# A change to a kernel

A Trainium2 kernel in raw Bass. Each change is traced through the code before it is run; then its result is given, and at the end why.

## The inputs

From the reference program:

~~~python
kernel_name = 'mk_early_fusion_d2_tok_img1024_r4_b6b0b3'
~~~

The reference program's inputs, by name, type and shape:

~~~text
x: float32 [32, 3, 96, 96]
txt: float32 [32, 32, 256]
L0_tok_ln1_g: float32 [768]
L0_tok_ln1_b: float32 [768]
L0_tok_W_proj: float32 [768, 256]
L0_tok_b_proj: float32 [256]
L0_tok_ln2_g: float32 [256]
L0_tok_ln2_b: float32 [256]
L0_tok_cls_token: float32 [1, 1, 256]
L0_tok_pos_emb: float32 [1, 37, 256]
L0_attn_w_qkv: float32 [256, 768]
L0_attn_w_proj: float32 [256, 256]
L0_attn_b_proj: float32 [256]
L0_ffn_Wr: float32 [256, 8]
L0_ffn_W1: float32 [8, 256, 1024]
L0_ffn_W2: float32 [8, 1024, 256]
L1_attn_weight: float32 [4096, 256]
L1_ffn_clip_x: float32 [1]
L1_ffn_clip_down: float32 [1]
L1_ffn_w_gate: float32 [704, 256]
L1_ffn_w_up: float32 [704, 256]
L1_ffn_w_down: float32 [256, 704]
~~~

## The kernel

This version passes the check below. Parts that the changes do not touch are left out, as marked.

~~~python
from contextlib import ExitStack
import concourse.bass as bass
from concourse import mybir
F32 = mybir.dt.float32
F32R = mybir.dt.float32r
BF16 = mybir.dt.bfloat16
I32 = mybir.dt.int32
U32 = mybir.dt.uint32
ALU = mybir.AluOpType
ACT = mybir.ActivationFunctionType
X = mybir.AxisListType.X
EPS = 1e-5
NB = 32
NPT = 36
NT = 69
D = 256
NH = 16
HD = D // NH
HP = 32
PAIRS = NB // 2
SIDE = 6
PIX = 16
ROWS = 3 * PIX
NE = 8
# ... lines 25 to 39 left out
def tokens(nc, k, ins):
    with ExitStack() as ctx:
        sb = lambda n, s, d=F32: ctx.enter_context(nc.sbuf_tensor(n, s, d))
        used = []
        sem = lambda n: used.append(ctx.enter_context(nc.semaphore(n))) or used[-1]
        img = [sb("img_hi", [128, ROWS, 96]), sb("img_lo", [64, ROWS, 96])]
        size = [128, 64]
        xn = [sb("xn_hi", [128, SIDE, ROWS * PIX]), sb("xn_lo", [64, SIDE, ROWS * PIX])]
# ... lines 48 to 57 left out
        mv = [sb(f"tok_mv{g}", [size[g], SIDE, 2]) for g in range(2)]
        rs = [sb(f"tok_rs{g}", [size[g], SIDE]) for g in range(2)]
# ... lines 60 to 62 left out
        mv2 = sb("tok_mv2", [NPT, NB, 2])
        rs2 = sb("tok_rs2", [NPT, NB])
# ... lines 65 to 75 left out
        s_rs = sem("s_tok_rstd")
        s_xn = sem("s_tok_xn")
# ... lines 78 to 85 left out
        s_rs2 = sem("s_tok_rstd2")
        nmr = sb("tok_nmr", [NPT, NB])
        s_nmr, s_zn, s_zg, s_pos = (sem(f"s_tok_{n}") for n in ("nmr", "zn", "zn_g", "tokens"))
        zero = sb("zero", [92, 6 * D])
# ... lines 90 to 93 left out
        def _(sp):
# ... lines 95 to 103 left out
            for g in range(NE * CAP // (92 * 6)):
                sp.dma_start(rows[g], zero[:]).then_inc(k.s_xd0, 16)
# ... lines 106 to 111 left out
        def _(act):
# ... lines 113 to 124 left out
            for w in range(3):
                for c in range(0, 6, 2):
# ... lines 127 to 130 left out
                    act.activation(xt[w % 2][:, c, :], bk[c % 2][:, 0:384], ACT.Identity,
                                   bias=b1[:, c % 2, c // 2:c // 2 + 1],
                                   scale=g1[:, c % 2, c // 2:c // 2 + 1]).then_inc(s_te[0], 1)
                for e in range(2):
                    act.wait_ge(s_z, 2 * w + e + 1)
                    src = bk[2 + e][:, 0:384].rearrange("p (w h b) -> p w h b", w=2, h=SIDE)
                    for v in range(2):
                        dst = zt[:, e].rearrange("p b (h w) -> p w h b", w=SIDE)[:, 2 * w + v]
                        i = act.activation(dst, src[:, v], ACT.Identity, bias=bp[:, e:e + 1])
                    i.then_inc(s_ze, 1)
            for q in range(NB // 4):
# ... lines 142 to 144 left out
                for j in range(4):
                    b = 4 * q + j
                    i = act.activation(zn[q % 2][:, j, :], bk[2 * (q % 4) + j // 2][0:NPT, D * (j % 2):D * (j % 2) + D],
                                       ACT.Identity, bias=nmr[:, b:b + 1], scale=rs2[:, b:b + 1])
                i.then_inc(s_zn, 1)
        @block.gpsimd
        def _(pool):
            attention_zeros(pool, k)
            pool.memset(zero[:], 0.0).then_inc(s_zero, 1)
            for g in range(2):
                pool.wait_ge(s_mv, g + 1)
                pool.tensor_scalar(rs[g][:], mv[g][:, :, 1], EPS, None, ALU.add).then_inc(s_ve, 1)
                pool.wait_ge(s_ve, g + 1)
                pool.tensor_tensor(rs[g][:], rs[g][:], k.mhalf[0:size[g], 0:SIDE], ALU.pow).then_inc(s_rs, 1)
            def positions(q):
                pool.wait_ge(s_zg, q + 1)
                pool.tensor_tensor(k.H[0:NPT, 4 * q:4 * q + 4, :], zn[q % 2][:],
                                   pos[:].unsqueeze(1).broadcast_to([NPT, 4, D]), ALU.add).then_inc(s_pos, 1)
            for q in range(NB // 4):
                pool.wait_ge(s_mv2, q + 1)
                v = rs2[:, 4 * q:4 * q + 4]
                pool.tensor_scalar(v, mv2[:, 4 * q:4 * q + 4, 1], EPS, None, ALU.add).then_inc(s_ve2, 1)
                pool.wait_ge(s_ve2, q + 1)
                pool.tensor_tensor(v, v, k.mhalf[0:NPT, 0:4], ALU.pow).then_inc(s_rs2, 1)
# ... lines 169 to 173 left out
        def _(dve):
            for g in range(2):
# ... lines 176 to 181 left out
                for w in range(SIDE):
                    i = dve.bn_aggr(mv[g][:, w, :], st[g][:, w].rearrange("p h s -> p (h s)"))
                i.then_inc(s_mv, 1)
            dve.wait_ge(s_row, 80)
            dve.tensor_tensor(cls[:], cls[:], pos0[:], ALU.add).then_inc(s_crow, 1)
            dve.tensor_tensor(pos[:], pos[:], b2[:], ALU.add).then_inc(s_crow, 1)
            dve.wait_ge(s_rs, 2)
            for w in range(SIDE):
                for g in range(2):
                    v = img[g][:, :, PIX * w:PIX * w + PIX]
                    o = xn[g][:, w, :].rearrange("p (r x) -> p r x", x=PIX)
                    i = dve.tensor_scalar(o, v, mv[g][:, w, 0:1], rs[g][:, w:w + 1], ALU.subtract, ALU.mult)
                i.then_inc(s_xn, 1)
            dve.wait_ge(s_col, 48)
            for w in range(3):
                for c in range(1, 6, 2):
# ... lines 198 to 200 left out
                    dve.tensor_scalar(xt[w % 2][:, c, :], bk[c % 2][:, 0:384],
                                      g1[:, c % 2, c // 2:c // 2 + 1], b1[:, c % 2, c // 2:c // 2 + 1],
                                      ALU.mult, ALU.add).then_inc(s_te[1], 1)
            def stats(q):
# ... lines 205 to 210 left out
                for j in range(4):
                    i = dve.bn_aggr(mv2[:, 4 * q + j, :], st2[:, 4 * q + j, :])
                i.then_inc(s_mv2, 1)
            def gain(q):
                dve.wait_ge(s_zn, q + 1)
                z = zn[q % 2][:]
                dve.tensor_tensor(z, z, g2[:].unsqueeze(1).broadcast_to([NPT, 4, D]), ALU.mult).then_inc(s_zg, 1)
            stats(0)
            for q in range(NB // 4):
                if q + 1 < NB // 4:
                    stats(q + 1)
                dve.wait_ge(s_rs2, q + 1)
                v = slice(4 * q, 4 * q + 4)
                dve.scalar_tensor_tensor(nmr[:, v], mv2[:, v, 0], -1.0, rs2[:, v], ALU.mult, ALU.mult).then_inc(s_nmr, 1)
# ... lines 225 to 228 left out
        def _(pe):
            pe.wait_ge(s_w, 16)
            for w in range(3):
                pe.wait_ge(s_xn, 2 * w + 2)
                for c in range(6):
# ... lines 234 to 236 left out
                    for v in range(2):
                        for g in range(2):
                            src = xn[g][:, 2 * w + v, 128 * c:128 * c + 128]
# ... lines 240 to 263 left out
    sb = lambda n, s, d=F32: ctx.enter_context(nc.sbuf_tensor(n, s, d))
# ... lines 265 to 291 left out
def attention(nc, k, ins):
    with ExitStack() as ctx:
        sb = lambda n, s, d=F32: ctx.enter_context(nc.sbuf_tensor(n, s, d))
        used = []
        sem = lambda n: used.append(ctx.enter_context(nc.semaphore(n))) or used[-1]
# ... lines 297 to 300 left out
        mv = two("at_mv", [NT, 2, 2])
        rs = two("at_rs", [NT, 2])
# ... lines 303 to 314 left out
        s_st, s_mv, s_ve, s_rs, s_hn = (sem(f"s_at_{n}") for n in ("stats", "meanvar", "vareps", "rstd", "hn"))
# ... lines 316 to 318 left out
        s_S, s_mx, s_sub, s_exp, s_sum, s_rc, s_nrm = (
            sem(f"s_at_{n}") for n in ("scores", "max", "sub", "exp", "sum", "recip", "norm"))
        s_T, s_te, s_PV, s_xa, s_xd, s_hb = (
            sem(f"s_at_{n}") for n in ("turned", "turned_sb", "pv", "out_by_act", "out_by_dve", "bias"))
# ... lines 323 to 326 left out
        LAST = PAIRS - 1
        HT, Q, K, V, PROJ, BACK = range(6)
        NTH = {HT: 0, K: 1, PROJ: 2, Q: 0, V: 1, BACK: 2}
        def use(i, q, what):
# ... lines 331 to 333 left out
            if isinstance(i, int) and 2 * i + q == LAST:
                return b, 3 * LAST + 1
            if isinstance(i, int) and 2 * i + q == PAIRS:
                return b, 3 * LAST + 2
# ... lines 338 to 344 left out
        def later(i, q, u, d):
            if u + d < 4:
                return i, q, u + d
            if isinstance(i, int) and 2 * i + q == LAST:
# ... lines 349 to 357 left out
        def all_pairs(eng, pair):
# ... lines 359 to 363 left out
            pair(LAST // 2, 0, True, True, False)
            pair(LAST // 2, 1, False, True, False)
        block = ctx.enter_context(nc.Block())
        @block.tensor
        def _(pe):
# ... lines 369 to 479 left out
            project(LAST // 2, 1, use(*end, PROJ))
            back(1, use(*end, PROJ), use(*end, BACK))
        @block.scalar
        def _(act):
# ... lines 484 to 488 left out
            def exps(i, q, u):
                act.wait_ge(s_sub, unit(i, q, u) + 1)
                act.activation(eb[u][:], eb[u][:], ACT.Exp, scale=HD ** -0.5).then_inc(s_exp, 1)
# ... lines 492 to 526 left out
        def _(dve):
            def ln_stats(i, q):
                for j in range(2):
                    x = dve.bn_stats(st[q][:, j, :], k.sample(i * 4 + (2 * q + j)))
# ... lines 531 to 533 left out
                for j in range(2):
                    x = dve.bn_aggr(mv[q][:, j, :], st[q][:, j, :])
                x.then_inc(s_mv, 1)
                dve.wait_ge(s_mv, i * 2 + (q + 1))
                dve.tensor_scalar(rs[q][:], mv[q][:, :, 1], EPS, None, ALU.add).then_inc(s_ve, 1)
            def ln_apply(i, q):
                dve.wait_ge(s_rs, i * 2 + (q + 1))
                for j in range(2):
                    x = dve.tensor_scalar(hn[q][:, j, :], k.sample(i * 4 + (2 * q + j)), mv[q][:, j, 0:1],
                                          rs[q][:, j:j + 1], ALU.subtract, ALU.mult)
                x.then_inc(s_hn, 1)
            def less_max(i, q, u):
# ... lines 546 to 549 left out
                dve.tensor_reduce(m, s, X, ALU.max).then_inc(s_mx, 1)
                dve.wait_ge(s_mx, n + 1)
                e = eb[u][:].rearrange("p (c h t) -> p c h t", c=2, h=4)
                dve.tensor_tensor(e, s, m.unsqueeze(3).broadcast_to([NT, 2, 4, NT]), ALU.subtract).then_inc(s_sub, 1)
            def sums(i, q, u):
                n = unit(i, q, u)
                dve.wait_ge(s_exp, n + 1)
                dve.tensor_reduce(sm[u][:], eb[u][:].rearrange("p (h t) -> p h t", h=8), X,
                                  ALU.add).then_inc(s_sum, 1)
# ... lines 559 to 571 left out
            def add_proj(i, q, u):
                b = filled(dve, u)
                h = k.samples(i * 4 + 2 * q, 2)
                dve.tensor_tensor(h, h, b[0:NT, :], ALU.add).then_inc(s_drained[u[0]], 1)
            def pair(i, q, nxt, prev, ln):
                ni, nq = after(i, q)
                bi, bq = before(i, q)
                for u in range(4):
# ... lines 580 to 591 left out
                    if ln and u == 2:
                        ln_apply(i + 1, q)
            for q in range(2):
                ln_stats(0, q)
                ln_apply(0, q)
# ... lines 597 to 601 left out
            add_proj(LAST // 2, 1, use(PAIRS // 2, 0, BACK))
        @block.gpsimd
        def _(pool):
            def ln_rstd(i, q):
                pool.wait_ge(s_ve, i * 2 + (q + 1))
                pool.tensor_tensor(rs[q][:], rs[q][:], k.mhalf[0:NT, 0:2], ALU.pow).then_inc(s_rs, 1)
            def norm(i, q, u):
                pool.wait_ge(s_rc, unit(i, q, u) + 1)
                e = eb[u][:].rearrange("p (h t) -> p h t", h=8)
                pool.tensor_tensor(e, e, rc[u][:].unsqueeze(2).broadcast_to([NT, 8, NT]),
                                   ALU.mult).then_inc(s_nrm, 1)
            def k_diag(i, q, j, m, u):
                drained(pool, u)
                pool.tensor_tensor(kd[q][:, j, m, :].rearrange("p (h t) -> p h t", h=8),
                                   kT[q][:, m, NT * j:NT * j + NT].unsqueeze(1).broadcast_to([128, 8, NT]),
                                   k.mask[:].unsqueeze(2).broadcast_to([128, 8, NT]), ALU.mult).then_inc(s_kd[j], 1)
            def bias(i, q, u):
                drained(pool, u)
                h = k.samples(i * 4 + 2 * q, 2)
                pool.tensor_tensor(h, h, k.bo[:].rearrange("p j d -> p (j d)"), ALU.add).then_inc(s_hb, 1)
            def pair(i, q, nxt, prev, ln):
                ni, nq = after(i, q)
                for u in range(4):
# ... lines 625 to 636 left out
                    if prev and u == 3:
                        bias(*before(i, q), use(i, q, BACK))
# ... lines 639 to 645 left out
            bias(LAST // 2, 1, use(PAIRS // 2, 0, BACK))
    clear(nc, used)
def route(nc, k, ins):
    G = 4
    with ExitStack() as ctx:
        sb = lambda n, s, d=F32: ctx.enter_context(nc.sbuf_tensor(n, s, d))
        used = []
        sem = lambda n: used.append(ctx.enter_context(nc.semaphore(n))) or used[-1]
# ... lines 654 to 660 left out
        mv = two("rt_mv", [NT, G, 2])
        rs = two("rt_rs", [NT, G])
# ... lines 663 to 677 left out
        s_w, s_c, s_st, s_ve, s_rs, s_x = (sem(f"s_rt_{n}") for n in ("w", "const", "stats", "vareps", "rstd", "x"))
# ... lines 679 to 751 left out
        def _(pool):
            def rstd(i, q):
                pool.wait_ge(s_ve, i * 2 + (q + 1))
                pool.tensor_tensor(rs[q][:], rs[q][:], k.mhalf[0:NT, 0:G], ALU.pow).then_inc(s_rs, 1)
            def scatter(i, q):
                pool.wait_ge(s_sl, i * 2 + (q + 1))
                pool.sem_inc(k.s_hold, 1)
                for j in range(G):
                    pool.indirect_dma_start(out=k.xd[:], out_offset=bass.IndirectOffsetOnAxis(sl[q][:, j:j + 1], 0),
# ... lines 761 to 786 left out
        def _(dve):
            def ln_stats(i, q):
                for j in range(G):
                    x = dve.bn_stats(st[q][:, j, :], k.sample(i * 8 + (4 * q + j)))
# ... lines 791 to 793 left out
                for j in range(G):
                    x = dve.bn_aggr(mv[q][:, j, :], st[q][:, j, :])
                x.then_inc(s_st, 1)
                dve.wait_ge(s_st, i * 4 + (2 * q + 2))
                dve.tensor_scalar(rs[q][:], mv[q][:, :, 1], EPS, None, ALU.add).then_inc(s_ve, 1)
            def ln_apply(i, q):
                dve.wait_ge(s_rs, i * 2 + (q + 1))
                if not (isinstance(i, int) and i == 0):
                    dve.wait_ge(s_sc[q], i * (16 * G))
                for j in range(G):
                    x = dve.tensor_scalar(xm[q][:, j, :], k.sample(i * 8 + (4 * q + j)), mv[q][:, j, 0:1],
                                          rs[q][:, j:j + 1], ALU.subtract, ALU.mult)
                x.then_inc(s_x, 1)
            def route_group(i, q):
# ... lines 808 to 823 left out
                dve.tensor_tensor(dl[q][:], lg[:], b4(m8[:, :, 0]), ALU.subtract).then_inc(s_dl, 1)
# ... lines 825 to 829 left out
                else:
                    step(dve.tensor_tensor(seen[q][:, 0, :], prev[:, G - 1, :], poh[:, G - 1, :], ALU.add))
                for j in range(1, G):
                    x = dve.tensor_tensor(seen[q][:, j, :], seen[q][:, j - 1, :], oh[q][:, j - 1, :], ALU.add)
# ... lines 834 to 837 left out
                step(dve.tensor_tensor(own[:].rearrange("p g e -> p (g e)"),
                                       oh[q][:].rearrange("p g e -> p (g e)"),
                                       bk[4 + q][0:NT, 0:G * NE], ALU.mult))
                step(dve.tensor_reduce(rk[:], own[:], X, ALU.add))
                step(dve.tensor_scalar(kp[:], rk[:], float(CAP), None, ALU.is_lt))
                step(dve.scalar_tensor_tensor(ad[:], ix[:], float(CAP), rk[:], ALU.mult, ALU.add))
                step(dve.tensor_scalar(ad[:], ad[:], float(NE * CAP), None, ALU.subtract))
                step(dve.tensor_tensor(ad[:], ad[:], kp[:], ALU.mult))
                if not (isinstance(i, int) and i == 0):
                    dve.wait_ge(s_sc[q], i * (16 * G))
                x = dve.tensor_scalar(sl[q][:], ad[:], float(NE * CAP), None, ALU.add)
                x.then_inc(s_sl, 1)
                dve.wait_ge(s_sl, i * 2 + (q + 1))
                step(dve.tensor_copy(k.slot[:, bass.ds(i * 8 + 4 * q, G)], sl[q][:]))
                dve.wait_ge(s_e, i * 2 + (q + 1))
                step(dve.tensor_reduce(se[:], dl[q][:], X, ALU.add))
                step(dve.reciprocal(se[:], se[:]))
                step(dve.tensor_tensor(k.gate[:, bass.ds(i * 8 + 4 * q, G)], se[:], kp[:], ALU.mult))
                assert n[0] == STEPS, n[0]
            def groups(i, nxt):
                route_group(i, 0)
                ln_apply(i, 1)
# ... lines 860 to 862 left out
                if nxt:
                    ln_apply(i + 1, 0)
# ... lines 865 to 867 left out
            ln_apply(0, 0)
# ... lines 869 to 875 left out
def expert_weights(sp, k, ins, e, q):
    pick = lambda n: ins[n][bass.ds(e, 1), :, :].rearrange("a r c -> (a r) c")
    sp.dma_start(k.w1[q][:], pick("L0_ffn_W1").rearrange("(c p) f -> p c f", p=128)).then_inc(k.s_w1[q], 16)
    sp.dma_start(k.w2[q][:], pick("L0_ffn_W2").rearrange("(f p) d -> p f d", p=128)).then_inc(k.s_w2[q], 16)
def experts(nc, k, ins):
    R, J = 92, 3
    NF = FF // 128
    with ExitStack() as ctx:
        sb = lambda n, s, d=F32: ctx.enter_context(nc.sbuf_tensor(n, s, d))
        sem = lambda n: ctx.enter_context(nc.semaphore(n))
# ... lines 886 to 900 left out
        LAST = NE // 2 - 1
        xd = k.xd.rearrange("(e j p) d -> e p j d", e=NE, j=J)
        yd = k.yd.rearrange("(e j p) d -> e p j d", e=NE, j=J)
        pick = lambda t, e: t[bass.ds(e, 1)].rearrange("a p j d -> (a p) j d")
# ... lines 905 to 909 left out
        def _(sp):
# ... lines 911 to 927 left out
            store(LAST, 0)
            store(LAST, 1)
# ... lines 930 to 932 left out
        def _(pe):
# ... lines 934 to 981 left out
            with pe.Fori(1, LAST) as i:
                expert(i, 0, True)
                expert(i, 1, True)
            expert(LAST, 0, True)
            expert(LAST, 1, False)
            back(LAST, 1)
# ... lines 988 to 1000 left out
        def _(dve):
# ... lines 1002 to 1005 left out
                dve.wait_ge(s_B, i * 2 + (q + 1))
                if not (isinstance(i, int) and i == 0):
                    dve.wait_ge(s_out[q], i * 16)
                dve.tensor_copy(ye[q][:, 0:2, :].rearrange("p j d -> p (j d)"), bk[6][0:R, :])
                dve.tensor_copy(ye[q][:, 2, :], bk[7][0:R, 0:D]).then_inc(s_ye, 1)
            def expert(i, q, nxt, prev=True):
                n = i * 2 + q
                for f in range(1, NF, 2):
                    dve.wait_ge(s_h, n * NF + f + 1)
                    dve.tensor_scalar(hid[q][:, f, :], bk[3][:, 0:CAP], 0.0, None, ALU.max).then_inc(s_hs[1], 1)
                    if prev and f == 1:
                        outputs(*((i, 0) if q == 1 else (i - 1, 1)))
                if nxt:
                    rows(*((i, 1) if q == 0 else (i + 1, 0)))
            rows(0, 0)
            expert(0, 0, True, False)
            expert(0, 1, True)
            with dve.Fori(1, LAST) as i:
                expert(i, 0, True)
                expert(i, 1, True)
            expert(LAST, 0, True)
            expert(LAST, 1, False)
            outputs(LAST, 1)
def tied_weights(nc, k, ins, pool, wst, s_in, s_hi, s_lo):
    w = ins["L1_attn_weight"].rearrange("(h c p) e -> p h c e", c=2, p=128)
    def load(g):
        pool.dma_start(wst[g % 2][:], w[:, 4 * g:4 * g + 4]).then_inc(s_in[g % 2], 16)
    load(0)
    load(1)
    for g in range(4):
        flat = lambda t: t.rearrange("p h c e -> p (h c e)")
        hi, lo, src = flat(k.wlh[:, 4 * g:4 * g + 4]), flat(k.wll[:, 4 * g:4 * g + 4]), flat(wst[g % 2][:])
        pool.wait_ge(s_in[g % 2], 16 * (g // 2) + 16)
        pool.tensor_copy(hi, src).then_inc(s_hi, 1)
        pool.wait_ge(s_hi, g + 1)
        pool.tensor_tensor(lo, src, hi, ALU.subtract).then_inc(s_lo, 1)
        if g < 2:
            pool.wait_ge(s_lo, g + 1)
            load(g + 2)
    pool.wait_ge(s_lo, 4)
def tied_attention(nc, k, ins):
    with ExitStack() as ctx:
        sb = lambda n, s, d=F32: ctx.enter_context(nc.sbuf_tensor(n, s, d))
        used = []
        sem = lambda n: used.append(ctx.enter_context(nc.semaphore(n))) or used[-1]
        two = lambda n, s, d=F32: [sb(f"{n}{i}", s, d) for i in range(2)]
        four = lambda n, s, d=F32: [sb(f"{n}{i}", s, d) for i in range(4)]
        yg = [two(f"ta_row{p}_", [NT, D]) for p in range(2)]
        sl = two("ta_slot", [NT, 2], U32)
# ... lines 1055 to 1060 stand in the diff
        yT = sb("ta_yT", [128, 2, Q4])
        yd = four("ta_ydiag", [128, HALF])
        eb = four("ta_e", [NT, HALF])
        sm = four("ta_sum", [NT, 8])
        rc = four("ta_rc", [NT, 8])
        ah = two("ta_at_hi", [NT, HALF], F32R)
        al = two("ta_at_lo", [NT, HALF], F32R)
        oh = two("ta_o_hi", [128, 4, 2, Q4], F32R)
        ol = two("ta_o_lo", [128, 4, 2, Q4], F32R)
        wT = sb("ta_wT", [128, 2, Q4])
        s_z, s_sl, s_row, s_st, s_mv, s_ve, s_rs, s_xn = (
            sem(f"s_ta_{n}") for n in ("zeroed", "slot", "row_added", "stats", "mv", "vareps", "rstd", "x"))
        s_yg = [sem(f"s_ta_rows{p}") for p in range(2)]
        s_xh, s_xl, s_F, s_yT = (sem(f"s_ta_{n}") for n in ("xhi", "xlo", "front", "yT"))
        s_yd, s_S, s_exp, s_sum, s_rc, s_nrm, s_T, s_ah, s_al = (
            sem(f"s_ta_{n}") for n in ("ydiag", "scores", "exp", "sum", "recip", "norm", "turned", "at_hi", "at_lo"))
        s_av, s_oh, s_ol = (sem(f"s_ta_{n}") for n in ("av", "o_hi", "o_lo"))
        s_W0 = sem("s_ta_first_half_by_w")
        s_Wg = sem("s_ta_group_by_w")
        s_wT = [sem(f"s_ta_wT{e}") for e in range(2)]
# ... lines 1081 to 1086 stand in the diff
        sc = k.ps[:, 0:2, :]
        tb = k.ps[:, 2:4, :]
        vb = k.ps[:, 4:6, :]
        wb = [k.bank[6], k.bank[7]]
        QUADS = NB // 4
        LAST = QUADS - 1
        zero = lambda n: isinstance(n, int) and n == 0
        def later(Q, u, d):
            if u + d < 8:
                return Q, u + d
            if isinstance(Q, int) and Q == LAST:
                return None
            return Q + 1, u + d - 8
        def unit(Q, u):
            return Q * 8 + u
        def all_quads(eng, quad):
            quad(0, True, True)
            with eng.Fori(1, LAST) as Q:
                quad(Q, False, True)
            quad(LAST, False, False)
        block = ctx.enter_context(nc.Block())
        @block.tensor
        def _(pe):
            def front(Q, p):
                pe.wait_ge(s_xn, Q * 2 + (p + 1))
                for c in range(2):
                    for j in range(2):
                        o = W2T * c + NT * j
                        x = pe.transpose(vb[:, 1, o:o + NT], xn[p][:, j, 128 * c:128 * c + 128],
                                         k.ident[0:NT, 0:NT])
                x.then_inc(s_F, 1)
            def back(Q, p):
                for e in range(2):
                    pe.wait_ge(s_wT[e], Q + 1)
                for j in range(2):
                    for e in range(2):
                        o, t = D * j + 128 * e, NT * (2 * p + j)
                        x = pe.transpose(vb[0:NT, 0, o:o + 128], wT[:, e, t:t + NT], k.ident[:])
                x.then_inc(s_B, 1)
            def scores(Q, u):
                g, p = u // 2, u % 2
                n = unit(Q, u)
                pe.wait_ge(s_yd, n + 1)
                if not zero(n):
                    pe.wait_ge(s_exp, n)
                for j in range(2):
                    t = NT * (2 * p + j)
                    x = pe.matmul(sc[0:NT, j, 0:CW], yT[:, g // 2, t:t + NT],
                                  yd[u % 4][:, CW * j:CW * j + CW], start=True, stop=True)
                x.then_inc(s_S, 1)
            def turn(Q, u):
                n = unit(Q, u)
                pe.wait_ge(s_nrm, n + 1)
                if not zero(n):
# ... lines 1141 to 1145 left out
            def weigh(Q, u, c):
                n, p = unit(Q, u), u % 2
                if not (zero(n) and c == 0):
# ... lines 1149 to 1158 left out
            def times_w(Q, u, part):
# ... lines 1160 to 1162 left out
                if part == 0 and g == 0 and not zero(Q):
# ... lines 1164 to 1174 left out
                    x.then_inc(s_Wg, 1)
                elif part == 1 and g == 3:
                    x.then_inc(s_W0, 1)
            def quad(Q, first, nxt):
                for u in range(8):
                    n = unit(Q, u)
                    w = u >= 2 or not first
                    fr = nxt and u in (5, 6)
                    bk = not first and u in (2, 3)
                    turn(Q, u)
                    n2 = later(Q, u, 2)
                    if n2:
                        scores(*n2)
                    if fr or bk:
                        pe.wait_ge(s_ol, n * 2)
                    if fr:
                        front(Q + 1, u - 5)
                    if bk:
                        back(Q - 1, u - 2)
                    if w:
                        times_w(Q, u, 0)
                    pe.wait_ge(s_al, n + 1)
                    if u < 2:
                        pe.wait_ge(s_xl, Q * 2 + (u + 1))
                    if fr:
                        pe.wait_ge(s_yT, Q * 2 + (u - 2))
                    if bk:
                        pe.wait_ge(s_add, Q * 2 + (u - 3))
                    weigh(Q, u, 0)
                    if w:
                        times_w(Q, u, 1)
                    weigh(Q, u, 1)
            front(0, 0)
            pe.wait_ge(s_yT, 1)
            front(0, 1)
            scores(0, 0)
            scores(0, 1)
            all_quads(pe, quad)
            for u in range(2):
                for part in range(2):
                    times_w(QUADS, u, part)
            back(LAST, 0)
            pe.wait_ge(s_add, 2 * LAST + 1)
            back(LAST, 1)
        @block.scalar
        def _(act):
            def copy(dst, src):
                return act.activation(dst, src, ACT.Copy)
            def turned_tokens(Q, p):
# ... lines 1224 to 1229 stand in the diff
                    act.wait_ge(s_av, Q * 16 + (2 * p - 2))
                copy(xh[:, 2 * p:2 * p + 2, :], xn[p][:]).then_inc(s_xh, 1)
            def exps(Q, u):
                act.wait_ge(s_S, unit(Q, u) + 1)
                act.activation(eb[u % 4][:].rearrange("p (c t) -> p c t", c=2), sc[0:NT, :, 0:CW], ACT.Exp,
                               scale=HD ** -0.5).then_inc(s_exp, 1)
            def turned(Q, u):
                act.wait_ge(s_T, unit(Q, u) + 1)
                copy(ah[u % 2][:].rearrange("p (c t) -> p c t", c=2), tb[0:NT, :, 0:CW]).then_inc(s_ah, 1)
            def values(Q, u, c):
                g, p = u // 2, u % 2
                act.wait_ge(s_av, unit(Q, u) * 2 + (c + 1))
                if c == 0 and p == 0 and not (zero(Q) and g < 2):
                    act.wait_ge(s_Wg, Q * 4 + (g - 1))
                copy(oh[g % 2][:, :, c, W2T * p:W2T * p + W2T].rearrange("p h (j t) -> p j h t", j=2),
                     vb[:, :, 0:CW].rearrange("p j (h t) -> p j h t", h=4)).then_inc(s_oh, 1)
            def product(Q, e):
                act.wait_ge(s_W0 if e == 0 else s_Wg, Q + 1 if e == 0 else Q * 4 + 4)
                copy(wT[:, e, :], wb[e][:, 0:Q4]).then_inc(s_wT[e], 1)
            def quad(Q, first, nxt):
                for u in range(8):
                    turned(Q, u)
                    n2 = later(Q, u, 2)
                    if n2:
                        exps(*n2)
                    if nxt and u in (5, 6):
                        turned_tokens(Q + 1, u - 5)
                    if nxt and u == 7:
                        x_high(Q + 1, 0)
# ... lines 1259 to 1268 stand in the diff
            exps(0, 1)
# ... lines 1270 to 1275 stand in the diff
                dve.wait_ge(s_yg[p], Q * 32 + 32)
                for j in range(2):
                    h = k.sample(Q * 4 + (2 * p + j))
                    x = dve.scalar_tensor_tensor(h, yg[p][j][:], k.gate[:, bass.ds(Q * 4 + (2 * p + j), 1)], h,
                                                 ALU.mult, ALU.add)
                x.then_inc(s_row, 1)
            def ln_stats(Q, p):
                m = Q * 2 + (p + 1)
                dve.wait_ge(s_row, m)
                dve.sem_inc(k.s_hold, 1)
                for j in range(2):
                    x = dve.bn_stats(st[:, j, :], k.sample(Q * 4 + (2 * p + j)))
                x.then_inc(s_st, 1)
                dve.wait_ge(s_st, m)
                dve.sem_inc(k.s_hold, 1)
                for j in range(2):
# ... lines 1292 to 1306 stand in the diff
                dve.tensor_reduce(sm[u % 4][:], eb[u % 4][:].rearrange("p (h t) -> p h t", h=8), X,
                                  ALU.add).then_inc(s_sum, 1)
                dve.wait_ge(s_sum, n + 1)
                dve.reciprocal(rc[u % 4][:], sm[u % 4][:]).then_inc(s_rc, 1)
            def turned(Q, u):
                dve.wait_ge(s_ah, unit(Q, u) + 1)
                r = lambda t: t.rearrange("p (c t) -> p c t", c=2)
                dve.tensor_tensor(r(al[u % 2][:]), tb[0:NT, :, 0:CW], r(ah[u % 2][:]),
                                  ALU.subtract).then_inc(s_al, 1)
            def values(Q, u, c):
                g, p = u // 2, u % 2
                dve.wait_ge(s_oh, unit(Q, u) * 2 + (c + 1))
                r = lambda t: t[g % 2][:, :, c, W2T * p:W2T * p + W2T].rearrange("p h (j t) -> p j h t", j=2)
                dve.tensor_tensor(r(ol), vb[:, :, 0:CW].rearrange("p j (h t) -> p j h t", h=4), r(oh),
                                  ALU.subtract).then_inc(s_ol, 1)
            def add(Q, p):
                dve.wait_ge(s_B, Q * 2 + (p + 1))
                h = k.samples(Q * 4 + 2 * p, 2)
                dve.tensor_tensor(h, h, vb[0:NT, 0, :], ALU.add).then_inc(s_add, 1)
            def next_stats(Q, p):
                m = Q * 2 + (p + 1)
                dve.wait_ge(s_add, m)
                dve.sem_inc(k.s_hold, 1)
                for j in range(2):
                    x = dve.bn_stats(st2[:, j, :], k.sample(Q * 4 + (2 * p + j)))
                x.then_inc(s_st2, 1)
            def next_var(Q, p):
                m = Q * 2 + (p + 1)
                dve.wait_ge(s_st2, m)
                dve.sem_inc(k.s_hold, 1)
                for j in range(2):
# ... lines 1338 to 1355 stand in the diff
                for u in range(8):
                    turned(Q, u)
                    n1 = later(Q, u, 1)
                    if not first and u in (2, 3):
# ... lines 1360 to 1368 stand in the diff
                        ln_stats(Q + 1, (u - 2) // 2)
                    if not first and u in (6, 7):
                        next_max(Q - 1, u - 6)
                    if not first and u in (5, 6):
                        next_stats(Q - 1, u - 5)
                    values(Q, u, 1)
                    if not first and u in (5, 6):
                        next_var(Q - 1, u - 5)
            dve.memset(k.amx[:], 0.0).then_inc(s_z2, 1)
            dve.wait_ge(s_z2, 1)
# ... lines 1379 to 1393 stand in the diff
            def rows(Q, p):
                if not zero(Q):
                    pool.wait_ge(s_row, Q * 2 + (p - 1))
                    pool.sem_inc(k.s_hold, 1)
                pool.tensor_copy(sl[p][:], k.slot[:, bass.ds(Q * 4 + 2 * p, 2)]).then_inc(s_sl, 1)
                pool.wait_ge(s_sl, Q * 2 + (p + 1))
                pool.sem_inc(k.s_hold, 1)
                for j in range(2):
                    pool.indirect_dma_start(out=yg[p][j][:], out_offset=None, in_=k.yd[:],
                                            in_offset=bass.IndirectOffsetOnAxis(sl[p][:, j:j + 1], 0),
                                            bounds_check=NE * CAP - 1, oob_is_err=False).then_inc(s_yg[p], 16)
            def rstd(Q, p):
                pool.wait_ge(s_ve, Q * 2 + (p + 1))
# ... lines 1407 to 1414 stand in the diff
                pool.tensor_tensor(xl[:, v, :], xn[p][:], xh[:, v, :], ALU.subtract).then_inc(s_xl, 1)
            def diagonal(Q, u):
                g, p = u // 2, u % 2
                if u < 2:
                    pool.wait_ge(s_yT, Q * 2 + (u + 1))
                y = yT[:, g // 2, W2T * p:W2T * p + W2T].rearrange("p (j t) -> p j t", j=2)
                mask = k.mask[:, 4 * (g % 2):4 * (g % 2) + 4]
                pool.tensor_tensor(yd[u % 4][:].rearrange("p (j h t) -> p j h t", j=2, h=4),
                                   y.unsqueeze(2).broadcast_to([128, 2, 4, NT]),
                                   mask.unsqueeze(1).unsqueeze(3).broadcast_to([128, 2, 4, NT]),
                                   ALU.mult).then_inc(s_yd, 1)
            def norm(Q, u):
                pool.wait_ge(s_rc, unit(Q, u) + 1)
                e = eb[u % 4][:].rearrange("p (h t) -> p h t", h=8)
                pool.tensor_tensor(e, e, rc[u % 4][:].unsqueeze(2).broadcast_to([NT, 8, NT]),
                                   ALU.mult).then_inc(s_nrm, 1)
            def quad(Q, first, nxt):
                for u in range(8):
                    n1, n3 = later(Q, u, 1), later(Q, u, 3)
                    if n1:
                        norm(*n1)
                    if n3:
                        diagonal(*n3)
                    if nxt and u == 7:
                        x_low(Q + 1, 0)
                    if not first and u == 0:
                        x_low(Q, 1)
                    if nxt and u in (0, 1):
                        rows(Q + 1, u)
                    if nxt and u in (2, 4):
                        rstd(Q + 1, (u - 2) // 2)
                    if not first and u in (5, 6):
                        next_rstd(Q - 1, u - 5)
            for p in range(2):
                for j in range(2):
                    pool.memset(yg[p][j][:], 0.0).then_inc(s_z, 1)
            pool.wait_ge(s_z, 4)
            rows(0, 0)
            rows(0, 1)
            rstd(0, 0)
            rstd(0, 1)
            for u in range(3):
                diagonal(0, u)
            x_low(0, 0)
            x_low(0, 1)
            norm(0, 0)
            all_quads(pool, quad)
            next_rstd(LAST, 0)
            next_rstd(LAST, 1)
# ... lines 1464 to 1469 left out
def mlp_tables(nc, k, sb, sem):
# ... lines 1471 to 1478 left out
    k.mv = sb("ml_mv", [NT, NB, 2])
    k.rs = sb("ml_rs", [NT, NB])
    k.amx = sb("ml_amx", [128, NB])
class MlpWeights:
    def __init__(self, nc, k, ins, ctx, sem):
        sb = lambda n, s, d=F32: ctx.enter_context(nc.sbuf_tensor(n, s, d))
# ... lines 1485 to 1493 left out
        (self.s_w, self.s_z, self.s_id, self.s_ch, self.s_inv, self.s_r, self.s_q, self.s_T, self.s_e,
         self.s_clip) = (sem(f"s_mw_{n}") for n in ("loaded", "zero", "ident", "step", "inverse", "rounded",
# ... lines 1496 to 1513 left out
    def scales(self, dve):
# ... lines 1515 to 1520 left out
        for s in (k.sg, k.su, self.sd):
            x = dve.tensor_scalar(s[:], s[:], 1.0 / QMAX, None, ALU.mult)
# ... lines 1523 to 1530 left out
    def rounded(self, act, t):
# ... lines 1532 to 1535 left out
        for j in range(m):
            x = act.activation(w[:, j, :], w[:, j, :], ACT.Identity, bias=self.magic[:, 0:1],
                               scale=self.inv[:, o + j:o + j + 1])
        x.then_inc(self.s_r, 1)
    def whole(self, act):
        act.wait_ge(self.s_r, 3)
        for w, b in ((self.wg, self.wgb), (self.wu, self.wub), (self.wd, self.wdb)):
            act.activation(b[:].rearrange("p m d -> p (m d)"), w[:].rearrange("p m d -> p (m d)"), ACT.Identity,
                           bias=self.magic[:, 1:2]).then_inc(self.s_q, 1)
# ... lines 1545 to 1585 left out
def mlp(nc, k, ins, out):
# ... lines 1587 to 1589 left out
    with ExitStack() as ctx:
        sb = lambda n, s, d=F32: ctx.enter_context(nc.sbuf_tensor(n, s, d))
        sem = lambda n: ctx.enter_context(nc.semaphore(n))
# ... lines 1593 to 1603 left out
        with ExitStack() as c2:
            s_g, s_gd, s_i = (sem(f"s_ml_{n}") for n in ("gmax", "over_partitions", "inverse"))
            with nc.Block() as block:
                @block.vector
                def _(dve):
                    dve.tensor_reduce(gmx[:], k.amx[:], X, ALU.max).then_inc(s_g, 1)
                    dve.wait_ge(s_gd, 1)
                    dve.scalar_tensor_tensor(sx[:], amax[:], 1.0 / QMAX, sig[:, 0:1], ALU.mult, ALU.mult).then_inc(s_g, 1)
                    dve.wait_ge(s_g, 2)
                    dve.reciprocal(ix[:], sx[:]).then_inc(s_i, 1)
                    dve.tensor_scalar(sg[:], sg[:], sx[:, 0:1], None, ALU.mult)
                    dve.tensor_scalar(su[:], su[:], sx[:, 0:1], None, ALU.mult)
                    dve.wait_ge(s_i, 1)
                    dve.tensor_scalar(k.rs[:], k.rs[:], ix[0:NT, 0:1], None, ALU.mult)
                @block.gpsimd
                def _(pool):
                    pool.wait_ge(s_g, 1)
                    pool.partition_all_reduce(amax[:], gmx[:], 128, bass.bass_isa.ReduceOp.max).then_inc(s_gd, 1)
        with ExitStack() as c2:
# ... lines 1623 to 1626 left out
            magic = c2.enter_context(nc.sbuf_tensor("ml_magic", [128, 2], F32))
            s_z, s_q0, s_q1, s_q2, s_xb, s_T, s_xT, s_gate, s_up, s_gt, s_h, s_mx, s_g, s_gd = (
                sem(f"s_mg_{n}") for n in ("zero", "scaled", "clipped", "rounded", "xb", "turned", "xT", "gate", "up", "silu", "h", "max",
                                           "gmax", "scale"))
            with nc.Block() as block:
                @block.gpsimd
                def _(pool):
# ... lines 1634 to 1638 left out
                    pool.partition_all_reduce(amax[:], gmx[:], 128, bass.bass_isa.ReduceOp.max).then_inc(s_gd, 1)
# ... lines 1640 to 1680 left out
                def _(act):
                    def rounded(i, q):
                        act.wait_ge(s_q1, i * 2 + (q + 1))
                        act.activation(xq[q][:], xq[q][:], ACT.Identity, bias=magic[0:NT, 0:1]).then_inc(s_q2, 1)
                    def whole(i, q):
# ... lines 1686 to 1689 left out
                        act.activation(xb[q][:], xq[q][:], ACT.Identity, bias=magic[0:NT, 1:2]).then_inc(s_xb, 1)
# ... lines 1691 to 1698 left out
                    def group(i, q, nxt):
                        n = i * 2 + q
                        ahead = (i, 1) if q == 0 else (i + 1, 0)
                        for m in range(MI):
# ... lines 1703 to 1707 left out
                            act.activation(gt[m % 2][0:p, :], bk[2 + m % 2][0:p, 0:GT], ACT.Silu,
                                           scale=sg[0:p, m:m + 1]).then_inc(s_gt, 1)
# ... lines 1710 to 1727 left out
                def _(dve):
                    def scaled(i, q):
                        if not (isinstance(i, int) and i == 0):
                            dve.wait_ge(s_xb, i * 2 + (q - 1))
                        for j in range(G):
                            b = i * (2 * G) + (q * G + j)
                            x = dve.tensor_scalar(xq[q][:, j, :], k.sample(b), k.mv[:, bass.ds(b, 1), 0],
                                                  k.rs[:, bass.ds(b, 1)], ALU.subtract, ALU.mult)
# ... lines 1736 to 1739 left out
                    def largest(i, q, m):
                        r = (i * 2 + q) * MI + m
                        dve.wait_ge(s_h, r + 1)
                        dve.tensor_reduce(hmx[0:PART[m], bass.ds(r, 1)],
                                          hh[0:PART[m], m, bass.ds(i * (2 * GT) + q * GT, GT)], X, ALU.max,
                                          apply_absolute_value=True).then_inc(s_mx, 1)
                    def group(i, q, nxt):
                        n = i * 2 + q
                        for m in range(MI):
# ... lines 1749 to 1754 left out
                            h = hh[0:p, m, bass.ds(i * (2 * GT) + q * GT, GT)]
                            dve.scalar_tensor_tensor(h, bk[4 + m % 2][0:p, 0:GT], su[0:p, m:m + 1],
                                                     gt[m % 2][0:p, :], ALU.mult, ALU.mult).then_inc(s_h, 1)
# ... lines 1758 to 1769 left out
                    dve.wait_ge(s_mx, GN * MI)
                    dve.tensor_reduce(gmx[:], hmx[:], X, ALU.max).then_inc(s_g, 1)
                    dve.wait_ge(s_gd, 1)
                    dve.scalar_tensor_tensor(sh[:], amax[:], 1.0 / QMAX, sig[:, 1:2], ALU.mult, ALU.mult).then_inc(s_g, 1)
                    dve.wait_ge(s_g, 2)
                    dve.reciprocal(ih[:], sh[:])
                    dve.tensor_scalar(srow[:], srow[:], sh[0:NT, 0:1], None, ALU.mult)
        with ExitStack() as c2:
# ... lines 1778 to 1780 left out
            magic = c2.enter_context(nc.sbuf_tensor("ml_magic2", [128, 1], F32))
            s_z, s_q1, s_q2, s_hb, s_D, s_dn, s_res = (
                sem(f"s_md_{n}") for n in ("zero", "q1", "q2", "hb", "down", "scaled", "residual"))
            s_out = sem("s_out")
            with nc.Block() as block:
                @block.sync
                def _(sp):
                    with sp.Fori(0, GN) as g:
                        sp.wait_ge(s_res, g + 1)
                        for a, b, c in ((0, NPT, 1), (NPT, NPT + 1, 0), (NPT + 1, NT, NPT + 1)):
                            sp.dma_start(out[bass.ds(g * G, G), c:c + b - a, :].rearrange("b s d -> s b d"),
                                         k.H[a:b, bass.ds(g * G, G), :]).then_inc(s_out, 16)
                    sp.wait_ge(s_out, 48 * GN)
                @block.gpsimd
                def _(pool):
                    pool.memset(magic[:], -ROUND).then_inc(s_z, 1)
                    with pool.Fori(0, GN // 2) as i:
                        for q in range(2):
                            pool.wait_ge(s_dn, i * (2 * G) + (q * G + G))
                            h = k.samples(i * (2 * G) + q * G, G)
                            pool.tensor_tensor(h, h, dn[q][:].rearrange("p j d -> p (j d)"), ALU.add).then_inc(s_res, 1)
                @block.vector
                def _(dve):
                    def scaled(i, q):
# ... lines 1805 to 1807 left out
                        h = hh[:, :, bass.ds(i * (2 * GT) + q * GT, GT)]
                        dve.tensor_scalar(hq[q][:], h, ih[:, 0:1], QMAX, ALU.mult, ALU.min).then_inc(s_q1, 1)
                        dve.wait_ge(s_q1, n + 1)
                        v = hq[q][:].rearrange("p m t -> p (m t)")
                        dve.tensor_scalar(v, v, -QMAX - 1.0, ROUND, ALU.max, ALU.add).then_inc(s_q2, 1)
                    def group(i, q, nxt):
# ... lines 1814 to 1817 left out
                        for j in range(G):
                            dve.wait_ge(s_D, i * (2 * G) + (q * G + j + 1))
                            dve.tensor_tensor(dn[q][:, j, :], bk[j % 4][0:NT, 0:D], srow[:], ALU.mult).then_inc(s_dn, 1)
# ... lines 1821 to 1829 left out
                def _(act):
                    act.wait_ge(s_z, 1)
                    def whole(i, q):
# ... lines 1833 to 1836 left out
                        act.activation(hb[q][:, :, :, 0:NT].rearrange("p m j t -> p (m j) t"),
                                       hq[q][:].rearrange("p m (j t) -> p (m j) t", j=G), ACT.Identity,
                                       bias=magic[:, 0:1]).then_inc(s_hb, 1)
# ... lines 1840 to 1861 left out
def build(nc, ins, out):
    with ExitStack() as ctx:
        sb = lambda n, s, d=F32: ctx.enter_context(nc.sbuf_tensor(n, s, d))
        sem = lambda n: ctx.enter_context(nc.semaphore(n))
# ... lines 1866 to 1869 left out
        k.sample = lambda b: k.H[:, bass.ds(b, 1), :].rearrange("p a d -> p (a d)")
        k.samples = lambda b, n: k.H[:, bass.ds(b, n), :].rearrange("p a d -> p (a d)")
        k.ident = sb("ident", [128, 128])
        k.mhalf = sb("minus_half", [128, 8])
        k.mask = sb("head_mask", [128, 8])
        k.sem = sem
# ... lines 1876 to 1901 left out
def constants(nc, k, sem):
    s_zero = sem("s_ident_zeroed")
    s_mask = sem("s_mask_step")
    with nc.Block() as block:
        @block.gpsimd
        def _(pool):
            pool.memset(k.mhalf[:], -0.5)
# ... lines 1909 to 1938 left out
~~~

## The check

Each version is built for the chip and then run in the instruction-level simulator with its race detector on. The run must end, and the outputs must be finite and agree with the reference within bounds. A version can fail by a data race, a semaphore race, a deadlock, NaN or inf, wrong values, a read of memory that it has not written, or a refusal by the build. The simulator fills memory that was never written with NaN and refuses most reads of bytes that still belong to an earlier tile.

## Change 1, to the kernel above

~~~diff
--- before.py
+++ after.py
@@ -1055,6 +1055,7 @@
         st = sb("ta_st", [NT, 2, 6])
         mv = sb("ta_mv", [NT, 2, 2])
         rs = sb("ta_rs", [NT, 2])
+        nm = sb("ta_nm", [NT, 2])
         xn = two("ta_x", [NT, 2, D])
         xh = sb("ta_xhi", [NT, 4, D], F32R)
         xl = sb("ta_xlo", [NT, 4, D], F32R)
@@ -1081,6 +1082,9 @@
         s_B, s_add = sem("s_ta_back"), sem("s_ta_added")
         st2 = sb("ta_st2", [NT, 2, 6])
         mv2 = sb("ta_mv2", [NT, 2, 2])
+        rs2 = sb("ta_rs2", [NT, 2])
+        nm2 = sb("ta_nm2", [NT, 2])
+        s_nm, s_nm2 = sem("s_ta_nm"), sem("s_ta_next_nm")
         y2 = sb("ta_y2", [NT, 2, D])
         s_st2, s_mv2, s_ve2, s_rs2, s_y2, s_mx, s_z2 = (
             sem(f"s_ta_next_{n}") for n in ("stats", "mv", "vareps", "rstd", "y", "max", "zeroed"))
@@ -1224,6 +1228,21 @@
                 act.wait_ge(s_F, Q * 2 + (p + 1))
                 copy(yT[:, :, W2T * p:W2T * p + W2T],
                      vb[:, 1, 0:2 * W2T].rearrange("p (c t) -> p c t", c=2)).then_inc(s_yT, 1)
+            def norm_x(Q, p):
+                act.wait_ge(s_nm, Q * 2 + (p + 1))
+                if not zero(Q):
+                    act.wait_ge(s_F, Q * 2 + (p - 1))
+                    act.wait_ge(s_xl, Q * 2 + (p - 1))
+                for j in range(2):
+                    x = act.activation(xn[p][:, j, :], k.sample(Q * 4 + (2 * p + j)), ACT.Identity,
+                                       bias=nm[:, j:j + 1], scale=rs[:, j:j + 1])
+                x.then_inc(s_xn, 1)
+            def next_y(Q, p):
+                act.wait_ge(s_nm2, Q * 2 + (p + 1))
+                for j in range(2):
+                    x = act.activation(y2[:, j, :], k.sample(Q * 4 + (2 * p + j)), ACT.Identity,
+                                       bias=nm2[:, j:j + 1], scale=rs2[:, j:j + 1])
+                x.then_inc(s_y2, 1)
             def x_high(Q, p):
                 act.wait_ge(s_xn, Q * 2 + (p + 1))
                 if not zero(Q):
@@ -1259,10 +1278,15 @@
                     if not first and u == 0:
                         x_high(Q, 1)
                     values(Q, u, 0)
+                    if not first and u in (6, 7):
+                        next_y(Q - 1, u - 6)
+                    if nxt and u in (3, 5):
+                        norm_x(Q + 1, (u - 3) // 2)
                     values(Q, u, 1)
                     if not first and u < 2:
                         product(Q - 1, u)
             for p in range(2):
+                norm_x(0, p)
                 turned_tokens(0, p)
                 x_high(0, p)
             exps(0, 0)
@@ -1270,6 +1294,8 @@
             all_quads(act, quad)
             product(LAST, 0)
             product(LAST, 1)
+            next_y(LAST, 0)
+            next_y(LAST, 1)
         @block.vector
         def _(dve):
             def add_rows(Q, p):
@@ -1292,15 +1318,13 @@
                     x = dve.bn_aggr(mv[:, j, :], st[:, j, :])
                 x.then_inc(s_mv, 1)
                 dve.wait_ge(s_mv, m)
+                if not (zero(Q) and p == 0):
+                    dve.wait_ge(s_xn, Q * 2 + p)
                 dve.tensor_scalar(rs[:], mv[:, :, 1], EPS, None, ALU.add).then_inc(s_ve, 1)
-            def ln_apply(Q, p):
-                dve.wait_ge(s_rs, Q * 2 + (p + 1))
-                if not zero(Q):
-                    dve.wait_ge(s_xl, Q * 2 + (p - 1))
-                for j in range(2):
-                    x = dve.tensor_scalar(xn[p][:, j, :], k.sample(Q * 4 + (2 * p + j)), mv[:, j, 0:1],
-                                          rs[:, j:j + 1], ALU.subtract, ALU.mult)
-                x.then_inc(s_xn, 1)
+            def ln_shift(Q, p):
+                m = Q * 2 + (p + 1)
+                dve.wait_ge(s_rs, m)
+                dve.scalar_tensor_tensor(nm[:], mv[:, :, 0], -1.0, rs[:], ALU.mult, ALU.mult).then_inc(s_nm, 1)
             def sums(Q, u):
                 n = unit(Q, u)
                 dve.wait_ge(s_exp, n + 1)
@@ -1338,18 +1362,16 @@
                     x = dve.bn_aggr(mv2[:, j, :], st2[:, j, :])
                 x.then_inc(s_mv2, 1)
                 dve.wait_ge(s_mv2, m)
-                dve.tensor_scalar(k.rs[:, bass.ds(Q * 4 + 2 * p, 2)], mv2[:, :, 1], EPS, None, ALU.add)
+                dve.tensor_scalar(rs2[:], mv2[:, :, 1], EPS, None, ALU.add)
                 dve.tensor_copy(k.mv[:, bass.ds(Q * 4 + 2 * p, 2), :].rearrange("p a s -> p (a s)"),
                                 mv2[:].rearrange("p a s -> p (a s)")).then_inc(s_ve2, 1)
-            def next_max(Q, p):
+            def next_shift(Q, p):
                 m = Q * 2 + (p + 1)
                 dve.wait_ge(s_rs2, m)
-                for j in range(2):
-                    b = Q * 4 + (2 * p + j)
-                    x = dve.tensor_scalar(y2[:, j, :], k.sample(b), k.mv[:, bass.ds(b, 1), 0],
-                                          k.rs[:, bass.ds(b, 1)], ALU.subtract, ALU.mult)
-                x.then_inc(s_y2, 1)
-                dve.wait_ge(s_y2, m)
+                dve.tensor_copy(k.rs[:, bass.ds(Q * 4 + 2 * p, 2)], rs2[:])
+                dve.scalar_tensor_tensor(nm2[:], mv2[:, :, 0], -1.0, rs2[:], ALU.mult, ALU.mult).then_inc(s_nm2, 1)
+            def next_max(Q, p):
+                dve.wait_ge(s_y2, Q * 2 + (p + 1))
                 dve.tensor_reduce(k.amx[0:NT, bass.ds(Q * 4 + 2 * p, 2)], y2[:], X, ALU.max,
                                   apply_absolute_value=True).then_inc(s_mx, 1)
             def quad(Q, first, nxt):
@@ -1360,9 +1382,11 @@
                         add(Q - 1, u - 2)
                     if n1:
                         sums(*n1)
+                    if nxt and u in (3, 5):
+                        ln_shift(Q + 1, (u - 3) // 2)
+                    if not first and u in (6, 7):
+                        next_shift(Q - 1, u - 6)
                     values(Q, u, 0)
-                    if nxt and u in (3, 5):
-                        ln_apply(Q + 1, (u - 3) // 2)
                     if nxt and u in (1, 3):
                         add_rows(Q + 1, (u - 1) // 2)
                     if nxt and u in (2, 4):
@@ -1379,15 +1403,17 @@
             for p in range(2):
                 add_rows(0, p)
                 ln_stats(0, p)
-                ln_apply(0, p)
+                ln_shift(0, p)
             sums(0, 0)
             all_quads(dve, quad)
             for p in range(2):
                 add(LAST, p)
+                if p == 1:
+                    next_shift(LAST, 0)
+                    next_max(LAST, 0)
                 next_stats(LAST, p)
                 next_var(LAST, p)
-            next_max(LAST, 0)
-            dve.wait_ge(s_mx, 2 * LAST + 1)
+            next_shift(LAST, 1)
             next_max(LAST, 1)
         @block.gpsimd
         def _(pool):
@@ -1407,8 +1433,7 @@
                 pool.tensor_tensor(rs[:], rs[:], k.mhalf[0:NT, 0:2], ALU.pow).then_inc(s_rs, 1)
             def next_rstd(Q, p):
                 pool.wait_ge(s_ve2, Q * 2 + (p + 1))
-                v = k.rs[:, bass.ds(Q * 4 + 2 * p, 2)]
-                pool.tensor_tensor(v, v, k.mhalf[0:NT, 0:2], ALU.pow).then_inc(s_rs2, 1)
+                pool.tensor_tensor(rs2[:], rs2[:], k.mhalf[0:NT, 0:2], ALU.pow).then_inc(s_rs2, 1)
             def x_low(Q, p):
                 pool.wait_ge(s_xh, Q * 2 + (p + 1))
                 v = slice(2 * p, 2 * p + 2)
~~~

### Trace

1. Hunks in order.
- New SBUF buffer `nm` [NT,2].
- New `rs2`, `nm2` [NT,2] and semaphores `s_nm`, `s_nm2`.
- ACT gains `norm_x` (reads H, `nm`, `rs`; writes `xn[p]`; increments `s_xn`) and `next_y` (reads H, `nm2`, `rs2`; writes `y2`; increments `s_y2`).
- ACT's quad calls `next_y` at u=6,7 and `norm_x` at u=3,5 between the two `values`. The prologue gains `norm_x(0, p)`, the epilogue two `next_y`.
- DVE's `ln_stats` gains a wait on `s_xn`; `ln_apply` becomes `ln_shift`.
- `next_var` writes `rs2` instead of `k.rs`; `next_shift` copies `rs2` to `k.rs` and writes `nm2`; `next_max` keeps only the wait and the reduction.
- DVE's quad moves the shifts before `values(Q, u, 0)`; its epilogue is reordered and loses a wait on `s_mx`.
- Pool's `next_rstd` works on `rs2`.

2. Operands. `act.activation(..., ACT.Identity, bias=nm[:, j:j + 1], scale=rs[:, j:j + 1])` takes fp32 [69,1] pointers from partition 0 and an SBUF input. The Trainium skill's ScalarE page allows bias and scale as per-partition pointers. With `nm = -mean*rs`, scale·x+bias equals (x−mean)·rs up to rounding. Both `scalar_tensor_tensor` calls have [69,2] shapes throughout, with `mv[:, :, 0]` at step 2, and all operands start in quadrant 0. Pool's pow stays in SBUF. The names `ta_nm`, `ta_nm2`, `ta_rs2` collide with no printed buffer. Growth is 32 bytes per partition before any padding. Legal.

3. `rs` and `nm` are single buffers now read by another engine. Can DVE overwrite `rs` while ACT reads it? At (0,0) no wait is needed. At (0,1) `dve.wait_ge(s_xn, Q * 2 + p)` asks for 1, which is `norm_x(0,0)` complete. At (1,0) it asks for 2, at (3,1) for 7, at (7,1) for 15: always every earlier `norm_x`. The write of `nm` in `ln_shift` comes after `s_rs`, which follows `s_ve`, which follows this wait. So the wait covers both buffers.

4. `mv`: `bn_aggr` for the next p precedes the `s_xn` wait. Its last reader is `ln_shift`, on DVE itself; ACT never reads `mv`. In the prologue, `ln_shift(0,0)` is followed by `add_rows(0,1)` and waits on `s_row` 2 and `s_st` 2, both signalled by later DVE instructions. VectorE is a strict FIFO, and the next operation does not start until the pipe empties, so the read is over before `bn_aggr` writes.

5. Who still uses `xn[p]` when `norm_x(Q,p)` writes it? For Q=1, p=0 it waits for `s_F` ≥ 1, PE's `front(0,0)`, and `s_xl` ≥ 1, Pool's `x_low(0,0)`. The `x_low` waits on `s_xh`, so the ACT copy in `x_high` is done too. For (1,1) both thresholds are 2. For Q=7, p=1 both are 14. All three readers are covered. Afterwards `x_high`, `front` and `x_low` are gated by `s_xn`, or by `s_xh` behind it.

6. H as read by `norm_x`: `add_rows` wrote it, and `ln_stats` waited `s_row` m before anything leading to `s_nm`. H as read by `next_y`: `next_stats` waited `s_add` m, ahead of `s_nm2` in DVE's queue. A later write, `add(Q,p)`, comes only after `front`, which needed `s_xn`. Ordered both ways.

7. `rs2`, `mv2`, `nm2`, `y2` over a middle quad on DVE.
- u=5: `next_stats(0)`, then `next_var(0)` fills `mv2`, `rs2`.
- u=6: `next_shift(0)` waits `s_rs2`, writes `nm2`; `values(6,0)`; `next_max(0)` waits `s_y2`; `next_stats(1)`; `values(6,1)`; `next_var(1)` overwrites `mv2` and `rs2`.
- u=7: `next_shift(1)`, `values(7,0)`, `next_max(1)`.

Does `next_var(1)` overtake ACT's `next_y(0)`? No: `next_max(0)` has already waited for `s_y2`, signalled after ACT read `rs2` and `nm2`. That chain also proves DVE's own copy and shift finished. The next quad's `next_var(0)` follows `next_max(1)` likewise.
Does `next_y(1)` overwrite `y2` under the reduction of `next_max(0)`? It waits `s_nm2` for p=1, incremented by an instruction behind that reduction in DVE's FIFO, after several self-waits such as `s_st2`. Safe.

8. Is `rs2` complete when Pool sees `s_ve2`? The increment sits on the following `tensor_copy`; by the FIFO and drain the earlier `tensor_scalar` has ended. Pool's pow then signals `s_rs2`, which DVE awaits before the copy to `k.rs`. `mv2` was awaited through `s_mv2`. `k.rs` is next read in `mlp`, behind the end of this block.

9. Cycle at the front path? DVE u=2 runs `ln_stats(Q+1,0)`; its `s_xn` threshold 2Q+2 was met in the previous quad. Pool u=2 runs `rstd`; DVE u=3 runs `ln_shift` before `values`; ACT u=3 runs `norm_x` after `values(3,0)`. DVE u=4 needs `s_xn` 2Q+3, which ACT's u=3 gives without needing DVE past `ln_shift`. Pool u=4 does `norm(5)`, fed by `sums` at DVE u=4, then `rstd(Q+1,1)`. DVE u=5 shifts, ACT u=5 normalises.
PE u=5 `front(Q+1,0)` needs the u=3 product. PE u=6 `front(Q+1,1)` needs 2Q+4 from ACT u=5, whose `values(5,0)` needs only PE's `weigh(5,0)`. That in turn needs `s_yT` from ACT's `turned_tokens(Q+1,0)`, earlier in u=5. No loop.

10. Cycle at the tail path? DVE u=6 `next_shift(0)` needs Pool u=5 `next_rstd`. That sits behind `diagonal(Q+1,0)`, which needs `s_yT` 2Q+3 from ACT u=5. PE's `front` there waits `s_ol` for u=4, already produced. ACT u=6 `next_y(0)` needs `s_nm2`, issued before DVE's `values(6,0)`, so DVE is not waiting on ACT there. `next_max(0)` then waits for ACT, which can proceed. Pool u=6 follows DVE's `next_var(1)`; DVE u=7 follows it. Open chain.

11. Prologue: ACT `norm_x(0,0)` needs `s_nm` 1, from DVE `ln_shift(0,0)` after Pool `rstd(0,0)`. DVE `ln_stats(0,1)` then gets `s_xn` 1, Pool `rstd(0,1)` follows, and PE's `front(0,1)` waits `s_yT` 1 before reusing `vb`. No circle.
Epilogue: DVE `add(LAST,0)`, stats, var, `add(LAST,1)`, `next_shift(LAST,0)`, `next_max(LAST,0)`. ACT reaches `next_y(LAST,0)` after both products, which also feed PE's `back`. Pool's two `next_rstd` match. The removed `s_mx` wait protected `y2` from DVE's own rewrite; `y2` is now written by ACT under the chain in step 7.

12. Semaphores. `s_xn` and `s_y2` each have one incrementing engine, now ACT, one increment per (Q,p): 16 in all, matching every waiter. `s_nm` and `s_nm2` come only from DVE. All are created through `sem`, so they join `used`. The body of `clear` and the `s_hold` arrangement are left out.

13. Weighing: no fault found. The riskiest new access is ACT's read of the single-buffered `rs` against DVE's rewrite, closed by `dve.wait_ge(s_xn, Q * 2 + p)`; its twin on `rs2` is closed by `dve.wait_ge(s_y2, Q * 2 + (p + 1))`. Residual risk lies in unseen lines and rounding shifts. The version is expected to pass.

Verdict before the run: it passes the check (chance of passing: 88 in 100).

### Result

The version passed the check.

## Why change 1 passed

A near version failed with a data race:

~~~text
RaceCondition: Single-core race (core 0)
WRITE(ta_rs) without proper synchronization with prior op READ(ta_rs) which is Activation instruction #465, but this WRITE is only synchronized with Activation instructions through #464.
Prior Instruction I-5808 : ACT Activation wait:S[s_ta_nm]>=1 out=[dt.float32@ta_x0_set:[[512, 69], [1, 256]]] in=[dt.float32@H_set:[[8192, 69], [1, 256]], dt.float32@ta_nm_set:[[2, 69], [1, 1]], dt.float32@ta_rs_set:[[2, 69], [1, 1]], 0] func=ActivationFunctionType.Identity 
[cut]
~~~

From that version to this one:

~~~diff
--- before.py
+++ after.py
@@ -1239,8 +1239,5 @@
                 x.then_inc(s_xn, 1)
             def next_y(Q, p):
-                m = Q * 2 + (p + 1)
-                act.wait_ge(s_nm2, m)
-                if not (zero(Q) and p == 0):
-                    act.wait_ge(s_mx, m - 1)
+                act.wait_ge(s_nm2, Q * 2 + (p + 1))
                 for j in range(2):
                     x = act.activation(y2[:, j, :], k.sample(Q * 4 + (2 * p + j)), ACT.Identity,
@@ -1322,4 +1319,6 @@
                 x.then_inc(s_mv, 1)
                 dve.wait_ge(s_mv, m)
+                if not (zero(Q) and p == 0):
+                    dve.wait_ge(s_xn, Q * 2 + p)
                 dve.tensor_scalar(rs[:], mv[:, :, 1], EPS, None, ALU.add).then_inc(s_ve, 1)
             def ln_shift(Q, p):
~~~

The riskiest change is that ACT now reads the single buffers `rs` and `nm` that DVE and Pool fill. Previously `ln_apply` read `rs` on DVE itself, ahead of the next `tensor_scalar` into `rs` in the same queue. With `norm_x` on ACT, `s_nm` tells ACT that the values are ready, but `s_nm` does not tell DVE that they have been read.

The line that closes this is `dve.wait_ge(s_xn, Q * 2 + p)` in `ln_stats`. At (0,1) it asks for 1, which is `norm_x(0,0)` complete; at (7,1) it asks for 15. Pool's pow and DVE's write of `nm` both follow it through `s_ve` and `s_rs`.

The near version lacks that wait. Its message names the unprotected reader: an Activation waiting `S[s_ta_nm]>=1`, writing `ta_x0` and reading `ta_rs`, so `norm_x(0,0)`. The writer is not named; it is likely the `tensor_scalar` into `rs` for (0,1). The rule comes from the message: a write must be synchronised past every earlier read of the same bytes by another engine, and this one reached only #464, short of the read at #465.

The other hunk only drops a wait on `s_mx` in `next_y`, which `s_nm2` already covers because `next_shift` is queued on DVE behind the earlier `next_max`.

On a chip. No chip run of this version is shown, and a pass in the simulator leaves that open.

The trace in hindsight. The forecast was right, and step 3 decided it: its thresholds 1, 2, 7 and 15 recount correctly. Step 5's 1, 2 and 14, the 2Q+3 and 2Q+4 of steps 9 and 10, and step 12's 16 also hold. Step 2's 32 bytes is wrong: `nm`, `rs2` and `nm2` are three [NT, 2] fp32 buffers, 24 bytes per partition before padding, which changes nothing in the verdict.

Step 4 is false in "the next operation does not start until the pipe empties": the Trainium skill's VectorE page adds that a next operation that is not held starts earlier. Between `ln_shift` and `bn_aggr` stand the self-waits on `s_row` and `s_st`, which step 4 also cites. Step 8 leans on the same "FIFO and drain"; queue order is what remains there.

Step 12 left `clear` and `s_hold` open; the pass settles them for the simulator only.

To carry over. When a consumer of a single-buffered statistic moves from the writing engine to another, look for a wait, before the next overwrite, on a semaphore that the new reader increments after its last read.
